# A change to a kernel

A Trainium2 kernel in raw Bass. Each change is traced through the code before it is run; then its result is given, and at the end why.

## The inputs

From the reference program:

~~~python
kernel_name = 'mk_decoder_postln_d4_seqx_r8_01f4f5'
~~~

The reference program's inputs, by name, type and shape:

~~~text
x: float32 [16, 128, 128]
ctx_1024: float32 [16, 128, 128]
mask_BxS2_bk1: bool [16, 128]
mask_BxS2_bk0: bool [16, 128]
L0_attn_Wq: float32 [128, 1024]
L0_attn_bq: float32 [1024]
L0_attn_Wkv: float32 [128, 256]
L0_attn_bkv: float32 [256]
L0_attn_Wo: float32 [1024, 128]
L0_xattn_Wq: float32 [128, 128]
L0_xattn_bq: float32 [128]
L0_xattn_Wk: float32 [128, 128]
L0_xattn_bk: float32 [128]
L0_xattn_Wv: float32 [128, 128]
L0_xattn_bv: float32 [128]
L0_xattn_Wo: float32 [128, 128]
L0_xattn_bo: float32 [128]
L0_ffn_router_w: float32 [8, 128]
L0_ffn_gate_w: float32 [8, 128, 256]
L0_ffn_gate_b: float32 [8, 256]
L0_ffn_up_w: float32 [8, 128, 256]
L0_ffn_up_b: float32 [8, 256]
L0_ffn_down_w: float32 [8, 256, 128]
L0_ffn_down_b: float32 [8, 128]
L1_attn_qkv_w: float32 [128, 384]
L1_attn_qkv_b: float32 [384]
L1_attn_proj_w: float32 [128, 128]
L1_attn_proj_b: float32 [128]
L1_attn_rel_bias: float32 [127, 16]
L1_xattn_Wq: float32 [128, 128]
L1_xattn_bq: float32 [128]
L1_xattn_Wk: float32 [128, 128]
L1_xattn_bk: float32 [128]
L1_xattn_Wv: float32 [128, 128]
L1_xattn_bv: float32 [128]
L1_xattn_Wo: float32 [128, 128]
L1_xattn_bo: float32 [128]
L1_ffn_We: float32 [8, 128, 128]
L1_ffn_be: float32 [8, 128]
L1_ffn_Wg: float32 [128, 8]
L1_ffn_bg: float32 [8]
L2_attn_W_Q: float32 [128, 128]
L2_attn_W_K: float32 [128, 128]
L2_attn_W_V: float32 [128, 128]
L2_attn_W_O: float32 [128, 128]
L2_xattn_Wq: float32 [128, 1024]
L2_xattn_Wkv: float32 [128, 2048]
L2_xattn_Wo: float32 [1024, 128]
L2_xattn_bo: float32 [128]
L2_ffn_w_gate: float32 [384, 128]
L2_ffn_w_up: float32 [384, 128]
L2_ffn_w_down: float32 [128, 384]
L3_attn_Wq: float32 [128, 128]
L3_attn_Wk: float32 [128, 128]
L3_attn_Wv: float32 [128, 128]
L3_attn_Wo: float32 [128, 128]
L3_xattn_g1: float32 [128]
L3_xattn_b1: float32 [128]
L3_xattn_g2: float32 [128]
L3_xattn_b2: float32 [128]
L3_xattn_Wq: float32 [128, 1024]
L3_xattn_Wkv: float32 [128, 2048]
L3_xattn_Wout: float32 [1024, 128]
L3_ffn_ln_gamma: float32 [128]
L3_ffn_ln_beta: float32 [128]
L3_ffn_fc1_q: int32 [128, 512]
L3_ffn_fc1_scales: float32 [1, 512]
L3_ffn_fc1_bias: float32 [512]
L3_ffn_fc2_q: int32 [512, 128]
L3_ffn_fc2_scales: float32 [4, 128]
L3_ffn_fc2_bias: float32 [128]
~~~

## The kernel

This version passes the check below. Parts that the changes do not touch are left out, as marked.

~~~python
from contextlib import ExitStack
import numpy as np
import concourse.bass as bass
from concourse import mybir
F32 = mybir.dt.float32
BF16 = mybir.dt.bfloat16
I32 = mybir.dt.int32
U8 = mybir.dt.uint8
ALU = mybir.AluOpType
ACT = mybir.ActivationFunctionType
AX = mybir.AxisListType
B, S, D = 16, 128, 128
G = 16
# ... lines 14 to 19 left out
PB = 8
PT_RING = 5
WINDOW = 64
# ... lines 23 to 25 left out
EARLY = {
    "mqa": [("q0", 6, "dve"), ("q1", 4, "dve"), ("kv", 5, "dve")],
    "h8": [("qk", 10, "act"), ("v", 5, "dve")],
    "h8p": [("qk", 10, "act"), ("v", 1, "dve")],
    "h8r": [("qk", 9, "dve"), ("v", 6, "dve")],
    "moe": [("router", 27, "dve"), ("gateT", 4, "act"), ("biases", 1, "dve")],
    "lin": [("router", 25, "dve"), ("gateT", 6, "act"), ("biases", 5, "dve")],
    "h64c": [("q0", 7, "act"), ("k0", 6, "act"), ("q1", 5, "act"), ("k1", 4, "act"), ("v0", 3, "act"), ("v1", 2, "act")],
    "h64m": [("q0", 10, "act"), ("k0", 9, "dve"), ("k1", 8, "act"), ("q1", 7, "dve"), ("k2", 6, "act"), ("k3", 5, "dve"), ("v0", 4, "act"), ("v2", 3, "dve"), ("v1", 3, "act"), ("v3", 1, "dve")],
    "ffn": [],
    "down": [],
# ... lines 37 to 42 stand in the diff
STAGES = {
    "scores": tuple(k for k in UNITS if k not in ("lin", "down")),
    "max": SOFTMAX + ("moe",),
    "negmax": ("mqa", "h64m") + H8,
    "moved": ("h64c", "h64m", "h8p"),
# ... lines 48 to 76 left out
BANKS = {
# ... lines 78 to 81 left out
    "moe": {"scores": (0, 1, 2, 3), "second": (4, 5), "use": (6, 7)},
    "lin": {"second": (4, 5), "use": (6, 7)},
    "h64c": {"scores": (0, 1, 2, 3), "second": (4,), "use": (6, 7), "values": (5,)},
    "h64m": {"scores": (0, 1, 2, 3), "second": (4,), "use": (6, 7), "values": (5,)},
    "ffn": {"scores": (0, 1, 2), "second": (3, 4), "use": (5, 6, 7)},
    "down": {"use": (6, 7)},
# ... lines 88 to 93 stand in the diff
    def __init__(self, name, kind, mask=None, ctx=False, bias=False, out_bias=False):
        self.name, self.kind, self.mask, self.ctx, self.bias, self.out_bias = name, kind, mask, ctx, bias, out_bias
LOOP_A = [
    Layer("L0_attn", "mqa", mask="causal"),
    Layer("L0_xattn", "h8", mask="causal", ctx=True, bias=True, out_bias=True),
    Layer("L0_ffn", "moe"),
# ... lines 100 to 111 left out
class Plan:
    def __init__(self, layers):
        self.layers = layers
        self.steps = [(L, b) for L in range(len(layers)) for b in range(G)]
        self.before = {s: self.steps.index((L - 1, b)) for s, (L, b) in enumerate(self.steps) if L}
        self.units, self.first, self.last = [], [], []
        for s, (L, b) in enumerate(self.steps):
# ... lines 119 to 123 left out
        for stage in LEAD:
            self.due[stage] = self.placed(stage)
        self.spread, self.choice = {}, {}
        self.masks, self.context = {}, {}
        for s, (L, b) in enumerate(self.steps):
            if self.kind(s) == "h64m" or self.kind(s) == "h64c" and b == 0:
                self.masks.setdefault(self.first[s] - 8, []).append(s)
            if self.kind(s) == "h64c":
                self.context.setdefault(self.first[s], []).append(s)
        self.early, self.after = {}, {}
        for s in range(len(self.steps)):
            for name, ahead, eng in EARLY_AHEAD if self.ahead(s) else EARLY[self.kind(s)]:
                made = self.last[self.before[s]] + self.later("take", self.before[s]) if s in self.before else -16
# ... lines 137 to 142 stand in the diff
                if name == "gateT":
                    self.choice.setdefault(at - 2, []).append(s)
            for what in self.rest(s):
                self.after.setdefault(self.last[s] + self.later(what, s), []).append((what, s))
# ... lines 147 to 158 left out
        self.at = {(s, name): u for u, (s, name, _) in enumerate(self.uses)}
        self.bank, self.prior = {}, {}
# ... lines 161 to 174 left out
        normalised = [(half, s) for half in self.after for what, s in self.after[half] if what == "normalise"]
        assert sorted(normalised) == sorted(normalised, key=lambda x: x[1])
    def placed(self, stage):
        slots, at, before = {}, -99, -99
        for m, (s, i) in enumerate(self.units):
            kind = self.kind(s)
# ... lines 181 to 188 stand in the diff
            at, before = now, at
        return slots
    def closes(self, m):
        s, i = self.units[m]
        return i % 4 == 3 if self.kind(s) in H8 + ("h64m",) else i % 2 == 1 if self.kind(s) == "h64c" else True
    def masked_by_dve(self, s):
# ... lines 195 to 200 stand in the diff
        return sum(self.kind(t) in SOFTMAX for t in range(s)) % n
    def layer(self, s):
        return self.layers[self.steps[s][0]]
    def kind(self, s):
        return self.layer(s).kind
    def next_kind(self, s):
        L = self.steps[s][0] + 1
# ... lines 208 to 223 left out
        if stage in ("pt_act", "pt_dve"):
# ... lines 225 to 227 left out
        if stage in ("values", "outs"):
# ... lines 229 to 234 left out
        return sum(self.kind(s) in STAGES[stage] for s, _ in self.units[:n + 1])
# ... lines 236 to 242 left out
        if self.kind(s) not in TURNED:
# ... lines 244 to 247 left out
def heads_view(ap, n):
    return ap.rearrange("p (n k) -> p n k", n=n)
# ... lines 250 to 257 left out
def quantised_ffn(sb, sem, w, w_in, dram, kept, scope, space, state, ident, neg_half, banks, wide, load_more, cols_of, halves=None):
# ... lines 259 to 265 left out
        return dve.tensor_reduce(to, of, axis=AX.X, op=ALU.max, apply_absolute_value=True)
# ... lines 267 to 308 left out
    CX, KV, stage, kept_halves, stored = halves
# ... lines 310 to 313 left out
    wide_full, wide_taken, fc_ready = sem("wide_full"), sem("wide_taken"), kept["fc_ready"]
# ... lines 315 to 328 left out
    def sync(sp):
        for layer in LOOP_C[1:]:
            sp.dma_start(w[layer.name][:, :], dram[layer.name]).then_inc(w_in[layer.name], 16)
# ... lines 332 to 341 left out
    def vector(dve):
        done = [5]
        def link(op):
            done[0] += 1
            op.then_inc(chain_dve, 1)
            dve.wait_ge(chain_dve, done[0])
        def scale(k):
            if k in BY_ROW:
                dve.wait_ge(top_spread, BY_ROW.index(k) + 1)
                of = top_col
            else:
                dve.wait_ge(max_all, BY_POOL.index(k) + 1)
                of = gmax[:, k:k + 1]
# ... lines 355 to 451 left out
    def tensor(pe):
# ... lines 453 to 484 left out
        for u in range(4):
            pe.wait_ge(bank_taken, N_ALL - 6 + u)
            at = cols_of["L3_xattn"][("WqT", "WkT")[u // 2]][0]
# ... lines 488 to 514 left out
    def scalar(act):
        act.activation(warm[:, 0:1], neg_half[:, 0:1], ACT.Sigmoid)
        for u in range(N_W):
            act.wait_ge(bank_full, u + 1)
            act.activation(wt[:, 3 * u:3 * u + 3, :], heads_view(banks[u][:, 0:3 * P], 3), ACT.Copy).then_inc(bank_taken, 1)
        def turned_x(t):
            act.wait_ge(bank_full, x_at[t] + 1)
            act.activation(xqt[:, t * 512:(t + 1) * 512], banks[x_at[t] % 8][:, :], ACT.Copy).then_inc(bank_taken, 1)
        def hidden(k):
            act.wait_ge(bank_full, h_at(k) + 1)
            act.activation(quarter(k), banks[h_at(k) % 8][:, :], ACT.Copy).then_inc(bank_taken, 1)
# ... lines 526 to 550 left out
        for u in range(4):
            act.wait_ge(wide_full, u + 1)
            to = (wide_q, wide_k)[u // 2]
            act.activation(to[:, 4 * (u % 2):4 * (u % 2) + 4, :], heads_view(banks[u][:, :], 4), ACT.Copy, scale=0.125 if u < 2 else 1.0).then_inc(wide_taken, 1)
        act.wait_ge(w_in["L3_xattn"], 16)
        g, e = (w["L3_xattn"][:, c:c + 1] for c in (cols_of["L3_xattn"]["g1"][0], cols_of["L3_xattn"]["b1"][0]))
        for u in range(4, N_WIDE):
            act.wait_ge(wide_full, u + 1)
            act.activation(KV[:, 4 * (u - 4):4 * (u - 4) + 4, 0, :], heads_view(banks[u][:, :], 4), ACT.Identity, scale=g, bias=e).then_inc(wide_taken, 1)
        def halves_taken(low, high):
            for i in range(low, high):
# ... lines 562 to 565 left out
                act.activation(slots[slot_of(m)][:, part_i], half_bank(i)[:, :], ACT.Copy).then_inc(wide_taken, 1)
# ... lines 567 to 585 left out
def decoder_kernel(nc, dram, out, cols):
    ctx = ExitStack()
    with ctx:
# ... lines 589 to 595 left out
        w_in = {k: sem(f"w_in_{k}") for k in cols}
        body_names = ["x_out",
# ... lines 598 to 601 left out
                      "scores_ready", "negmax_ready", "moved", "exp_done", "rsum_ready", "norm_done",
                      "second_ready", "pt_act", "pt_dve", "values_ready", "out_taken", "sums_taken", "divided",
                      "silu_done", "gate_done", "acc_done", "acc_start", "scaled", "summed",
                      "resid_ready",
                      "logits_ready", "route_exp", "route_ready",
                      "var_ready", "rstd_ready", "x_ready", "stat2_ready", "rstd2_ready", "norm2_ready",
                      "chain_dve", "chain_pool", "keymask_ready",
                      "ctx_stats", "ctx_rstd", "ctx_norm"]
        sems = {n: sem("body_" + n) for n in body_names}
        nums = sorted(x.num for x in sems.values())
        assert nums == list(range(nums[0], nums[-1] + 1))
        body_range = range(nums[0], nums[-1] + 1)
        banks = [ctx.enter_context(nc.psum_tensor(f"bank{i}", [P, 512], F32)) for i in range(8)]
        const = sb("const", [P, sum(n for _, n in cols["const"].values())])
# ... lines 616 to 621 left out
        neg_half = sb("neg_half", [P, G])
        ones = sb("ones", [P, 32])
        kept = {"wq": sb("wq", [P, 9, D]), "wr": sb("wr", [P, 9, D])}
        for name, n in (("bmax", 36), ("bscale", 36), ("binv", 36), ("xmax", B)):
            kept[name] = sb(name, [P, n])
        for name in ("chain", "wq_ready", "state_max", "fc_ready"):
            kept[name] = sem("b_" + name)
# ... lines 629 to 631 left out
        CX = first_pack[:, 0:G * D].rearrange("p (g d) -> p g d", g=G)
# ... lines 633 to 638 left out
        def load_given(sp, name, to):
            of = dram[name][0:1]
            if name == "mask_bk1":
                sp.dma_start(to[:, :], of.rearrange("a (g k) -> k (a g)", k=S), allow_slow_non_contiguous=True).then_inc(given_in[name], 16)
                return
            of = of.rearrange("a n -> (a n)").partition_broadcast(P) if name[:4] == "mask" else of.rearrange("a p n -> p (a n)")
            sp.dma_start(to[:, :, :].rearrange("p a n -> p (a n)"), of).then_inc(given_in[name], 16)
        near_in = sem("near_in")
        keys_in, values_in = ([sem(f"{n}_in{k}") for k in range(2)] for n in ("keys", "values"))
        qkv_in, bias_in, table_in, tables_ready, ones_ready = (sem(n) for n in ("qkv_in", "bias_in", "table_in", "tables_ready", "ones_ready"))
        def load_first(sp, w, given, near):
            first = LOOP_A[0].name
# ... lines 651 to 655 left out
            sp.dma_start(w[first][:, 0:a + n], dram[first][:, 0:a + n]).then_inc(qkv_in, 16)
            sp.dma_start(w[first][:, o:z + m], dram[first][:, o:z + m]).then_inc(bias_in, 16)
            sp.dma_start(const[:, e:], dram["const"][:, e:]).then_inc(table_in, 16)
            sp.dma_start(const[:, 0:e], dram["const"][:, 0:e]).then_inc(w_in["const"], 16)
            sp.dma_start(w[first][:, a + n:o], dram[first][:, a + n:o]).then_inc(w_in[first], 16)
# ... lines 661 to 664 left out
            for layer in LOOP_A[1:]:
                if layer.kind == "h64c":
                    a, n = cols[layer.name]["Wo"]
                    sp.dma_start(w[layer.name][:, a + n:], dram[layer.name][:, a + n:]).then_inc(w_in[layer.name], 16)
                    sp.dma_start(w[layer.name][:, 0:a], dram[layer.name][:, 0:a]).then_inc(w_in[layer.name], 16)
                    to, of = (x[:, a:a + n].rearrange("p (u c d) -> p u c d", u=2, c=4) for x in (w[layer.name], dram[layer.name]))
                    for j in range(4):
                        for odd in range(2):
                            for t in range(2):
                                sp.dma_start(to[32 * j:32 * j + 32, :, 2 * odd + t, :], of[64 * odd + 32 * t:64 * odd + 32 * t + 32, :, j, :]).then_inc(w_in[layer.name], 16)
                elif layer.kind == "h8p":
                    a, n = cols[layer.name]["relpos"]
                    sp.dma_start(w[layer.name][:, :], dram[layer.name][:, 0:a]).then_inc(w_in[layer.name], 16)
                    of = dram[layer.name][:, a:a + n].rearrange("p (h k) -> p h k", k=S)
                    for half in range(2):
                        rows = slice(WINDOW * half, WINDOW * half + WINDOW)
                        sp.dma_start(near[rows, :, :], of[rows, :, rows]).then_inc(near_in, 16)
                else:
                    sp.dma_start(w[layer.name][:, :], dram[layer.name]).then_inc(w_in[layer.name], 16)
# ... lines 684 to 686 left out
            sp.dma_start(kept["wq"][:, :, :].rearrange("p c d -> p (c d)"), dram["L2_ffn"]).then_inc(w_in["L2_ffn"], 16)
        def make_tables(dve, w, qpe, kpe, pair_pick):
# ... lines 689 to 695 left out
            for half in range(2):
                rows = slice(WINDOW * half, WINDOW * half + WINDOW)
# ... lines 698 to 701 left out
        def run_loop(tag, plan, w, scope, last_loop, given, ffn, down=None, space=None, wide_q=None, wide_k=None, halves=None):
# ... lines 703 to 718 left out
            if last_loop:
                KV, stage, kept_halves, stored = halves
                H = stage[:, 0, :].rearrange("p (a j k) -> p a j k", a=PB, j=2)
                V64 = space[:, 0:4096].rearrange("p (a o d) -> p a o d", a=2, o=2)
# ... lines 723 to 731 left out
            else:
                st6c = sb(tag + "st6c", [P, G, 6], scope=scope)
                mvc = sb(tag + "mvc", [P, G, 2], scope=scope)
                vec = sb(tag + "vec", [P, G], scope=scope)
                rstdc = sb(tag + "rstdc", [P, G], scope=scope)
                qpe = sb("qpe", [P, 8, S], scope=scope)
                kpe = sb("kpe", [P, S], scope=scope)
                Qs = sb(tag + "qs", [P, 2, 8, S], scope=scope)
                inv = sb(tag + "inv", [P, 2, 2, S], scope=scope)
                ends = sb(tag + "ends", [P, 4096], scope=scope)
                K64 = ends[:, 0:2048].rearrange("p (a c k) -> p a c k", a=2, c=8)
                V64 = ends[:, 2048:4096].rearrange("p (a o d) -> p a o d", a=2, o=1)
# ... lines 744 to 747 left out
                near = sb(tag + "near", [P, 16, WINDOW], scope=scope)
# ... lines 749 to 758 left out
                rank = sb(tag + "rank", [P, G, NE], scope=scope)
                pick = sb(tag + "pick", [P, G, NE], scope=scope)
# ... lines 761 to 766 stand in the diff
                gate_wide = sb(tag + "gate_wide", [P, 2, P], scope=scope)
            kinds = [layer.kind for layer in plan.layers]
            pieces = {plan.first[kinds.index("h64c") * G + 4 + 2 * k]: k for k in range(5)} if not last_loop else {}
            names = [plan.layers[L].name for L, _ in plan.steps]
            def used(eng, s, name):
                u = plan.at[s, name]
# ... lines 773 to 779 left out
            def after_reader(eng, s, name):
                wait_once(eng, *used(eng, s, name))
# ... lines 782 to 794 left out
            def wide(kind):
                return 4 * WINDOW if kind == "h8p" else 512
            def loaded(s):
                return 16 * sum(plan.ahead(t) and plan.ring(t, 2) == plan.ring(s, 2) for t in range(s + 1))
# ... lines 799 to 804 stand in the diff
                wait_once(eng, w_in["const"], 16)
            def weights(eng, s):
                wait_once(eng, w_in[names[s]], 18 * 16 if plan.kind(s) == "h64c" else 16)
# ... lines 808 to 811 left out
            def bank_of(what, k):
                return banks[plan.bank[what, k]]
            def bank_free(what, k):
                if plan.prior[what, k] is None:
                    return
                was, m = plan.prior[what, k]
                if was == "use":
                    after_reader(nc.tensor, *plan.uses[m][:2])
                    return
                kind = plan.unit(m)[2]
                if was == "values" and kind == "h64c":
                    wait_once(nc.tensor, sems["divided"], plan.count("divided", m))
                elif was == "second" and kind == "h64c":
                    wait_once(nc.tensor, sems["sums_taken"], plan.count("divided", m))
                elif was == "values":
                    wait_once(nc.tensor, sems["out_taken"], plan.count("outs", m))
                elif was == "second":
                    if plan.scaled_first(m):
                        wait_once(nc.tensor, sems["scaled"], plan.linear(plan.units[m][0]))
                        return
                    done = "acc" if kind in STAGES["acc"] else plan.copier(m)
                    wait_once(nc.tensor, sems["acc_done" if done == "acc" else done], plan.count(done, m))
                elif kind == "moe":
                    wait_once(nc.tensor, sems["gate_done"], plan.count("gate", m))
                elif kind == "ffn":
                    wait_once(nc.tensor, sems["silu_done"], plan.count("silu", m))
                elif kind in STAGES["moved"]:
                    wait_once(nc.tensor, sems["moved"], plan.count("moved", m))
                else:
                    wait_once(nc.tensor, sems["exp_done"], plan.count("exp", m))
            def probs_free(eng, n):
                before = [m for m in range(n - PB, -1, -PB) if plan.unit(m)[2] in SOFTMAX][:1]
                for m in before:
                    if plan.unit(m)[2] == "h64c":
                        m += not plan.closes(m)
                        wait_once(eng, sems["values_ready"], plan.count("values", m))
# ... lines 848 to 852 left out
            with nc.Block() as block:
                @block.sync
                def _(sp):
                    if not last_loop:
                        load_first(sp, w, given, near)
                    else:
                        ffn["sync"](sp)
                        for s in range(len(plan.steps)):
                            if plan.ahead(s):
                                m, r = plan.steps[s][1] - (G - AHEAD), plan.ring(s, 2)
                                sp.wait_ge(stored[slot_of(m)], stored_by(m + 1, slot_of(m)))
                                sp.wait_ge(sems["scores_ready"], plan.count("scores", plan.last[s - 2]))
                                sp.dma_start(KX[:, r, 0, :, :].rearrange("p c k -> p (c k)"), kept_halves[m][:, 0:1024]).then_inc(keys_in[r], 16)
                                sp.wait_ge(sems["values_ready"], plan.count("values", plan.last[s - 2]))
                                sp.dma_start(V64[:, r, 0, :], kept_halves[m][:, 1024:2048]).then_inc(values_in[r], 16)
                        for b in range(G):
                            sp.wait_ge(sems["x_ready"], (len(plan.layers) - 1) * G + b + 1)
# ... lines 870 to 872 left out
                def _(pe):
                    def open_use(s, name):
                        bank_free("use", plan.at[s, name])
                        return bank_of("use", plan.at[s, name])
                    def project(s, name):
                        kind, b = plan.kind(s), plan.steps[s][1]
                        bank = open_use(s, name)
                        if kind == "mqa":
# ... lines 881 to 887 stand in the diff
                            kv = CT
                            wait_once(pe, given_in["ctxT"], 16)
                        xt = XT[:, b, :]
# ... lines 891 to 920 left out
                        elif kind == "h64c":
                            half = int(name[1])
# ... lines 923 to 943 left out
                                    mm = pe.matmul(bank[:, j * 256:(j + 1) * 256], wide_k[:, 2 * i + j, :], KV[:, b, :, :].rearrange("p a k -> p (a k)"), start=True, stop=True)
                            else:
                                mm = pe.matmul(bank[:, :], KV[:, b, i // 2, :], W(s, "Wv")[:, (i % 2) * 512:(i % 2 + 1) * 512], start=True, stop=True)
# ... lines 947 to 953 stand in the diff
                            ffn["halves_left"](pe)
                        bank_free("scores", n)
                        if kind == "h64m":
                            after_reader(pe, s, f"q{i // 4}")
# ... lines 958 to 963 left out
                            for j in range(2):
                                for odd in range(2):
                                    rows = slice(64 * odd, 64 * odd + 64)
                                    mm = pe.matmul(heads_view(bank_of("scores", n + odd)[:, j * 256:(j + 1) * 256], 2), Q64[rows, plan.ring(s, 2), i + j, :],
                                                   KX[rows, plan.ring(s, 2), :, i + j, :], start=True, stop=True)
                                    if j == 1:
# ... lines 970 to 986 stand in the diff
                                for name, _, _ in EARLY[kind]:
                                    if name[0] != "v":
                                        after_reader(pe, s, name)
# ... lines 990 to 993 left out
                            if kind in H8:
                                pe.wait_ge(sems["masked"], (1 + sum(plan.kind(t) in H8 for t in range(s))))
                            if kind == "ffn":
                                if b == 0:
                                    weights(pe, s)
                                    wait_once(pe, kept["fc_ready"], 3)
# ... lines 1000 to 1003 left out
                        if kind in H8:
                            two = (n, n + 1)
                            bank_free("scores", n + 1)
                            if kind == "h8p":
                                for m in two:
# ... lines 1009 to 1013 left out
                                    mm.then_inc(sems["scores_ready"], 1)
# ... lines 1015 to 1018 left out
                            for m in two:
                                group = slice(32 * (i + m - n), 32 * (i + m - n) + 32)
                                pe.matmul(bank_of("scores", m)[:, :], QK[group, plan.ring(s, 2), 0, :], Kz[group, plan.ring(s, 2), :, :].rearrange("p j k -> p (j k)"),
                                          start=mask != "causal", stop=True).then_inc(sems["scores_ready"], 1)
# ... lines 1023 to 1036 left out
                        mm.then_inc(sems["scores_ready"], 1)
# ... lines 1038 to 1065 left out
                    def values(n):
                        s, i, kind, b = plan.unit(n)
                        if kind == "h64c":
                            if plan.closes(n):
# ... lines 1070 to 1077 left out
                                after_reader(pe, s, f"v{i // 2}")
                                bank_free("values", n)
                                for odd in range(2):
                                    for t in range(2):
# ... lines 1082 to 1088 stand in the diff
                        if not plan.closes(n):
                            return
                        stage = plan.copier(n)
                        if kind == "h64m":
# ... lines 1093 to 1104 left out
                        wait_once(pe, sems[stage], plan.count(stage, n))
# ... lines 1106 to 1122 left out
                        else:
                            for u in range(2):
                                for j in range(2):
                                    for c in range(2):
                                        for odd in range(2):
                                            at = 2 * u + j
# ... lines 1129 to 1178 left out
                def _(act):
                    def take(s, name):
# ... lines 1181 to 1200 left out
                        elif kind == "h64m" and name[0] == "q":
                            i = int(name[1])
                            op = act.activation(Q64[:, plan.ring(s, 2), 4 * i:4 * i + 4, :], heads_view(bank[:, :], 4), ACT.Copy)
                        elif name[0] == "q":
                            half = int(name[1])
# ... lines 1206 to 1212 stand in the diff
                        else:
                            to = plan.next_kind(s)
                            if to == "h64m":
# ... lines 1216 to 1227 left out
                    def front(n):
# ... lines 1229 to 1246 left out
                        elif kind == "moe":
                            if i == 0 and b == 0:
                                weights(act, s)
                            act.wait_ge(sems["scores_ready"], plan.count("scores", n))
# ... lines 1251 to 1256 left out
                        elif kind == "ffn":
                            act.wait_ge(sems["scores_ready"], plan.count("scores", n))
# ... lines 1259 to 1263 left out
                    def turned(n):
# ... lines 1265 to 1273 left out
                        if plan.copier(n) == "pt_act":
                            act.wait_ge(sems["second_ready"], plan.count("second", n))
                            m = plan.count("second", n) - 1
                            act.activation(PT[:, n % PT_RING, 0:wide(kind)], bank_of("second", n)[:, 0:wide(kind)], ACT.Copy).then_inc(sems["pt_act"], 1)
                    def outs(n):
# ... lines 1279 to 1282 left out
                        act.wait_ge(sems["values_ready"], plan.count("values", n))
# ... lines 1284 to 1315 left out
                def _(dve):
                    chain = [0]
                    def link(op):
                        chain[0] += 1
                        op.then_inc(sems["chain_dve"], 1)
                        dve.wait_ge(sems["chain_dve"], chain[0])
                    def take(s, name):
# ... lines 1323 to 1326 left out
                        if kind == "mqa" and name != "kv":
                            half = int(name[1])
# ... lines 1329 to 1399 left out
                    def front(n):
# ... lines 1401 to 1404 left out
                        if kind in STAGES["negmax"]:
                            heads = 2 if kind == "h64m" else 4
                            dve.wait_ge(sems["scores_ready"], plan.count("scores", n))
                            of = heads_view(bank[:, :], heads)
                            if kind in STAGES["moved"]:
                                of = heads_view(Pb[:, n % PB, 0:wide(kind)], heads)
# ... lines 1411 to 1413 left out
                                else:
                                    wait_once(dve, sems["keymask_ready"], attended(s, "h64m") + 1)
                                    add = over(key_mask[:, b % MASK_RING, :, :].rearrange("p a k -> p (a k)"), heads)
                                dve.tensor_tensor(of, heads_view(bank[:, 0:wide(kind)], heads), add, ALU.add).then_inc(sems["moved"], 1)
# ... lines 1418 to 1424 left out
                            dve.tensor_reduce(negmax[:, n % PB, 0:heads], of, axis=AX.X, op=ALU.max, negate=True).then_inc(sems["negmax_ready"], 1)
                        elif kind == "h64c":
                            wait_once(dve, sems["keymask_ready"], 1)
                            dve.wait_ge(sems["scores_ready"], plan.count("scores", n))
# ... lines 1429 to 1436 left out
                    def divide(n):
                        s, i, kind, b = plan.unit(n)
                        if kind == "h64c" and plan.closes(n):
                            k = plan.count("divided", n)
                            dve.wait_ge(sems["second_ready"], plan.count("second", n))
                            dve.reciprocal(inv[:, k % 2, :, :], heads_view(bank_of("second", n)[:, 0:2 * S], 2)).then_inc(sems["sums_taken"], 1)
                            dve.wait_ge(sems["sums_taken"], k)
                            dve.wait_ge(sems["values_ready"], plan.count("values", n))
# ... lines 1445 to 1453 left out
                    def back(n):
                        s, i, kind, b = plan.unit(n)
                        if plan.copier(n) == "pt_dve":
                            m = plan.count("second", n) - 1
                            dve.wait_ge(sems["second_ready"], m + 1)
                            dve.tensor_copy(PT[:, n % PT_RING, 0:wide(kind)], bank_of("second", n)[:, 0:wide(kind)]).then_inc(sems["pt_dve"], 1)
# ... lines 1460 to 1483 left out
                    def add_and_stats(s):
                        b, kind = plan.steps[s][1], plan.kind(s)
                        if kind in PROJECTED:
                            u = plan.at[s, "y"]
                            if plan.layer(s).out_bias:
                                dve.wait_ge(sems["resid_ready"], 1 + sum(plan.layer(t).out_bias for t in range(s)))
# ... lines 1490 to 1492 left out
                            dve.tensor_tensor(R[:, b % R_RING, :], bank_of("use", u)[:, 0:D], R[:, b % R_RING, :] if plan.layer(s).out_bias else X[:, b, :], ALU.add).then_inc(sems["proj_by_dve"], 1)
# ... lines 1494 to 1502 left out
                    def normalise(s):
                        b = plan.steps[s][1]
                        dve.wait_ge(sems["rstd_ready"], s + 1)
                        dve.tensor_scalar(X[:, b, :], R[:, b % R_RING, :], mv[:, b, 0:1], rstd[:, b:b + 1], ALU.subtract, ALU.mult).then_inc(sems["x_ready"], 1)
# ... lines 1507 to 1511 left out
                    def normalise_again(s):
                        b = plan.steps[s][1]
                        dve.wait_ge(sems["rstd2_ready"], 1 + sum(plan.affine_next(t) for t in range(s)))
                        dve.tensor_scalar(LH[:, b % R_RING, :], X[:, b, :], mv2[:, b, 0:1], rstd2[:, b:b + 1], ALU.subtract, ALU.mult).then_inc(sems["norm2_ready"], 1)
                    def context_stats(s):
                        b = plan.steps[s][1]
                        wait_once(dve, given_in["ctx"], 16)
                        link(dve.bn_stats(st6c[:, b, :], CX[:, b, :]))
                        link(dve.bn_aggr(mvc[:, b, :], st6c[:, b, :]))
                        dve.tensor_scalar(vec[:, b:b + 1], mvc[:, b, 1:2], EPS, None, ALU.add).then_inc(sems["ctx_stats"], 1)
                    def normalise_context(s):
                        b = plan.steps[s][1]
                        dve.wait_ge(sems["ctx_rstd"], b + 1)
                        dve.tensor_scalar(CX[:, b, :], CX[:, b, :], mvc[:, b, 0:1], rstdc[:, b:b + 1], ALU.subtract, ALU.mult).then_inc(sems["ctx_norm"], 1)
                    if last_loop:
                        ffn["vector"](dve)
                    else:
                        make_tables(dve, w, qpe, kpe, pair_pick)
                    for n in plan.slots():
                        if n in pieces:
                            ffn["weights"](dve, pieces[n])
                        for s in plan.context.get(n - 1, []):
                            normalise_context(s)
                        for s in plan.context.get(n, []):
                            context_stats(s)
                        for s in plan.choice.get(n - 1, []):
                            choose(s)
                        for what, s in plan.after.get(n, []):
                            if what == "stats":
                                add_and_stats(s)
                            if what == "normalise":
                                normalise(s)
                                if not last_loop and plan.next_kind(s) is None:
                                    ffn["state_max"](dve, plan.steps[s][1], sems["x_ready"], s + 1)
# ... lines 1546 to 1561 left out
                def _(pool):
                    chain = [0]
                    def link(op):
                        chain[0] += 1
                        op.then_inc(sems["chain_pool"], 1)
                        pool.wait_ge(sems["chain_pool"], chain[0])
                    def spread(s):
                        if plan.kind(s) == "h8r":
                            pool.wait_ge(sems["rope_ready"], 1 + sum(plan.kind(t) == "h8r" for t in range(s)))
# ... lines 1571 to 1580 left out
                    def start_sum(s):
# ... lines 1582 to 1584 left out
                        wait_once(pool, kept["fc_ready"], 3)
# ... lines 1586 to 1594 left out
                    def expert_sum(m):
# ... lines 1596 to 1598 left out
                        link(pool.tensor_tensor(t[:, 0:2, :], t[:, 0:2, :], t[:, 2:4, :], ALU.add))
                        link(pool.tensor_tensor(t[:, 0, :], t[:, 0, :], t[:, 1, :], ALU.add))
                        after_reader(pool, s, "biases")
                        pool.tensor_tensor(R[:, b % R_RING, :], R[:, b % R_RING, :], t[:, 0, :], ALU.add).then_inc(sems["summed"], 1)
                    def context_rstd(s):
                        b = plan.steps[s][1]
                        pool.wait_ge(sems["ctx_stats"], b + 1)
                        pool.tensor_tensor(rstdc[:, b:b + 1], vec[:, b:b + 1], neg_half[:, 0:1], ALU.pow).then_inc(sems["ctx_rstd"], 1)
                    def mask(s):
                        b = plan.steps[s][1]
                        if plan.kind(s) == "h64m":
                            if b >= MASK_RING:
                                wait_once(pool, sems["moved"], plan.count("moved", plan.last[s - MASK_RING]))
                            pool.wait_ge(given_in["mask_bk0"], 16)
# ... lines 1613 to 1627 left out
                    for n in plan.slots():
                        for s in plan.context.get(n, []):
                            context_rstd(s)
                        for what, s in plan.after.get(n, []):
                            b = plan.steps[s][1]
                            if what == "stats":
                                pool.wait_ge(sems["var_ready"], s + 1)
                                pool.tensor_tensor(rstd[:, b:b + 1], ve[:, b:b + 1], neg_half[:, 0:1], ALU.pow).then_inc(sems["rstd_ready"], 1)
                            if what == "normalise" and plan.affine_next(s):
                                pool.wait_ge(sems["stat2_ready"], 1 + sum(plan.affine_next(t) for t in range(s)))
                                pool.tensor_tensor(rstd2[:, b:b + 1], ve2[:, b:b + 1], neg_half[:, 0:1], ALU.pow).then_inc(sems["rstd2_ready"], 1)
# ... lines 1639 to 1654 left out
        with ExitStack() as scope:
# ... lines 1656 to 1660 left out
            ffn = quantised_ffn(sb, sem, w, w_in, dram, kept, scope, None, X, ident, neg_half, banks, None, None, cols)
            run_loop("a_", Plan(LOOP_A), w, scope, False, given, ffn)
        with ExitStack() as scope:
# ... lines 1664 to 1667 left out
            stage = sb("stage", [P, 2, 2048], scope=scope)
# ... lines 1669 to 1679 left out
            KV = sb("kv", [P, G, 2, S], scope=scope)
            kept_halves = nc.dram_tensor("kept_halves", (AHEAD, P, 2048), F32)
            stored = [sem(f"stored{k}") for k in range(4)]
            with ExitStack() as own:
                ffn = quantised_ffn(sb, sem, w, w_in, dram, kept, own, space, X, ident, neg_half, banks,
                                    (wide_q, wide_k, fc1, fc2, fc1_q, fc2_q, half_b2, q_in), load_context, cols, (CX, KV, stage, kept_halves, stored))
            run_loop("c_", Plan(LOOP_C), w, scope, True, given, ffn, ffn["down"], space, wide_q, wide_k, (KV, stage, kept_halves, stored))
def rope_tables():
# ... lines 1688 to 1695 left out
    rows = lambda a: np.tile(a.astype(f), (16, 1))
# ... lines 1697 to 1753 left out
def kernel(**inputs):
# ... lines 1755 to 1758 left out
    arrays, cols = {}, {}
    for name, parts in packs.items():
        cols[name], at = {}, 0
# ... lines 1762 to 1777 left out
    for name, a in arrays.items():
        dram[name] = nc.dram_tensor("in_" + name, a.shape, mybir.dt.from_np(a.dtype), kind="ExternalInput").ap()
# ... lines 1780 to 1784 left out
~~~

## The check

Each version is built for the chip and then run in the instruction-level simulator with its race detector on. The run must end, and the outputs must be finite and agree with the reference within bounds. A version can fail by a data race, a semaphore race, a deadlock, NaN or inf, wrong values, a read of memory that it has not written, or a refusal by the build. The simulator fills memory that was never written with NaN and refuses most reads of bytes that still belong to an earlier tile.

## Change 1, to the kernel above

~~~diff
--- before.py
+++ after.py
@@ -37,6 +37,7 @@
 }
 UNITS = {"down": 1, "mqa": 2, "h8": 4, "h8p": 4, "h8r": 4, "moe": 8, "lin": 2, "h64c": 4, "h64m": 8, "ffn": 2}
 H8 = ("h8", "h8p", "h8r")
+TOGETHER = {"h8": 2, "h8p": 2, "h8r": 2, "h64c": 4, "h64m": 2}
 TURNED = ("mqa", "h64m") + H8
 SOFTMAX = TURNED + ("h64c",)
 PROJECTED = SOFTMAX + ("down",)
@@ -88,6 +89,11 @@
 }
 AHEAD = 10
 EARLY_AHEAD = [("q0", 11, "act"), ("k0", 9, "dve"), ("q1", 7, "dve"), ("k1", 5, "act"), ("v2", 3, "dve"), ("v3", 1, "act")]
+KEPT = 4
+KEPT_FROM = 0
+KEPT_VALUES = 6
+KEPT_SLOT = 1
+KEPT_JOBS = ("k0", "k1", "v0", "v1")
 MASKED_BY_DVE = ("L0_attn",)
 PT_ACT = {"h8": (3,), "h8p": (3,), "h8r": (1, 2, 3)}
 class Layer:
@@ -137,6 +143,8 @@
                 if name in ("gateT", "biases"):
                     made += 2 + (name == "biases")
                 at = max(self.first[s] - ahead, made)
+                if self.made_before(s, name):
+                    at = self.made_at(s, name)
                 self.early.setdefault(at, []).append((s, name, eng))
                 if name == "qk":
                     self.spread.setdefault(at, []).append(s)
@@ -181,8 +189,8 @@
             if kind not in STAGES[stage]:
                 continue
             now = max(m - LEAD[stage].get(kind, LEAD[stage]["all"]), at, before + 1)
-            if stage == "scores" and kind in H8 + ("h64c", "h64m"):
-                now = at if i % 2 else max(now, at + 1)
+            if stage == "scores" and kind in TOGETHER:
+                now = at if i % TOGETHER[kind] else max(now, at + 1)
             now = max(now, self.when.get(m, now))
             self.when[m] = now
             slots.setdefault(now, []).append(m)
@@ -195,6 +203,17 @@
         return self.layer(s).mask == "causal" and self.layer(s).name in MASKED_BY_DVE
     def ahead(self, s):
         return self.kind(s) == "h64m" and self.steps[s][1] >= G - AHEAD
+    def kept(self, s):
+        return self.kind(s) == "h64c" and self.steps[s][1] < KEPT
+    def made_before(self, s, name):
+        b = self.steps[s][1]
+        return self.kind(s) == "h64c" and (name in KEPT_JOBS and b < KEPT or name[0] == "v" and b < KEPT_VALUES)
+    def made_at(self, s, name):
+        b = self.steps[s][1]
+        L = [layer.kind for layer in self.layers].index("lin")
+        if b >= KEPT:
+            return self.first[self.steps.index((L - 1, 3 + 6 * (b - KEPT) + 3 * int(name[1])))] + KEPT_SLOT
+        return self.first[self.steps.index((L, KEPT_FROM + 4 * b + KEPT_JOBS.index(name)))] + 0
     def later(self, what, s):
         return REST[what].get(self.kind(s), REST[what]["all"]) + (self.affine_next(s) and what in ("turn", "take"))
     def ring(self, s, n):
@@ -761,6 +780,12 @@
                 scaled_ring = ends[:, 0:1024].rearrange("p (a j d) -> p a j d", a=2, j=4)
                 pair_ring = ends[:, 1024:2048].rearrange("p (a j d) -> p a j d", a=2, j=4)
                 wsum = sb(tag + "wsum", [P, G], scope=scope)
+                a = cols["L0_ffn"]["gate_w"][0]
+                kept_context = []
+                for k in range(3):
+                    of = w["L0_ffn"][:, a + 2048 * k:a + 2048 * k + 2048]
+                    kept_context.append((of[:, 0:1024].rearrange("p (c k) -> p c k", c=8), of[:, 1024:2048]))
+                kept_context.append((qpe[:, :, :], near[:, :, :].rearrange("p a k -> p (a k)")))
                 winv = sb(tag + "winv", [P, G], scope=scope)
                 gatew = sb(tag + "gatew", [P, G, NE], scope=scope)
                 gatewT = sb(tag + "gatew_t", [P, 2, S], scope=scope)
@@ -799,6 +824,12 @@
             def stage_free(eng):
                 for k in range(2, 4):
                     wait_once(eng, stored[k], stored_by(AHEAD, k))
+            def context_keys(s):
+                if plan.kept(s):
+                    return kept_context[plan.steps[s][1]][0]
+                return K64[:, plan.ring(s, 2), :, :]
+            def context_values(s):
+                return kept_context[plan.steps[s][1]][1] if plan.kept(s) else V64[:, plan.ring(s, 2), 0, :]
             def attended(s, kind):
                 return sum(plan.kind(t) == kind for t in range(s))
             def constants_in(eng):
@@ -881,7 +912,7 @@
                             wait_once(pe, qkv_in, 16)
                         elif b == 0:
                             weights(pe, s)
-                        if name not in ("gateT", "biases") and kind != "h64m":
+                        if name not in ("gateT", "biases") and kind != "h64m" and not plan.made_before(s, name):
                             state_t_ready(pe, s)
                         kv = XT
                         if plan.layer(s).ctx and name != "q0" and name != "q1":
@@ -947,7 +978,7 @@
                         mm.then_inc(sems["proj_ready"], 1)
                     def scores(n):
                         s, i, kind, b = plan.unit(n)
-                        if kind in H8 + ("h64c", "h64m") and i % 2:
+                        if kind in TOGETHER and i % TOGETHER[kind]:
                             return
                         bank = bank_of("scores", n)
                         if last_loop and n == 0 + UNITS["down"] * G:
@@ -970,17 +1001,20 @@
                                         mm.then_inc(sems["scores_ready"], 1)
                             return
                         if kind == "h64c":
-                            after_reader(pe, s, f"q{i // 2}")
-                            after_reader(pe, s, f"k{i // 2}")
-                            bank_free("scores", n + 1)
-                            for j in range(4):
-                                c = 2 * i + j
-                                for odd in range(2):
-                                    rows = slice(64 * odd, 64 * odd + 64)
-                                    mm = pe.matmul(bank_of("scores", n + odd)[:, j * S:(j + 1) * S], K64[rows, plan.ring(s, 2), c, :], Qs[rows, plan.ring(s, 2), c, :],
-                                                   start=True, stop=True)
-                                    if j == 3:
-                                        mm.then_inc(sems["scores_ready"], 1)
+                            for half in range(2):
+                                after_reader(pe, s, f"q{half}")
+                                after_reader(pe, s, f"k{half}")
+                                m = n + 2 * half
+                                bank_free("scores", m)
+                                bank_free("scores", m + 1)
+                                for j in range(4):
+                                    c = 4 * half + j
+                                    for odd in range(2):
+                                        rows = slice(64 * odd, 64 * odd + 64)
+                                        mm = pe.matmul(bank_of("scores", m + odd)[:, j * S:(j + 1) * S], context_keys(s)[rows, c, :], Qs[rows, plan.ring(s, 2), c, :],
+                                                       start=True, stop=True)
+                                        if j == 3:
+                                            mm.then_inc(sems["scores_ready"], 1)
                             return
                         if i == 0:
                             if kind in SOFTMAX:
@@ -1082,7 +1116,7 @@
                                         for j in range(4):
                                             d = 64 * (4 * (i - 1) + 2 * j + odd) + 32 * t
                                             c = 2 * odd + t
-                                            mm = pe.matmul(bank_of("values", n)[32 * j:32 * j + 32, c * S:(c + 1) * S], V64[:, plan.ring(s, 2), 0, d:d + 32],
+                                            mm = pe.matmul(bank_of("values", n)[32 * j:32 * j + 32, c * S:(c + 1) * S], context_values(s)[:, d:d + 32],
                                                            Pb[:, (n - 1 + odd) % PB, j * S:(j + 1) * S], start=True, stop=True)
                                 mm.then_inc(sems["values_ready"], 1)
                             return
@@ -1206,7 +1240,10 @@
                             op = act.activation(Qs[:, plan.ring(s, 2), 4 * half:4 * half + 4, :], heads_view(bank[:, :], 4), ACT.Copy, scale=0.125)
                         elif kind == "h64c" and name[0] == "k":
                             half = int(name[1])
-                            op = act.activation(K64[:, plan.ring(s, 2), 4 * half:4 * half + 4, :], heads_view(bank[:, :], 4), ACT.Copy)
+                            op = act.activation(context_keys(s)[:, 4 * half:4 * half + 4, :], heads_view(bank[:, :], 4), ACT.Copy)
+                        elif kind == "h64c" and name[0] == "v":
+                            half = int(name[1])
+                            op = act.activation(context_values(s)[:, half * 512:(half + 1) * 512], bank[:, :], ACT.Copy)
                         elif name[0] == "v":
                             i = int(name[1])
                             op = act.activation(V64[:, plan.ring(s, 2), i // 2, (i % 2) * 512:(i % 2 + 1) * 512], bank[:, :], ACT.Copy)
~~~

### Trace

1. The diff, in order.
 - `TOGETHER` is new: 4 for "h64c", 2 for the H8 kinds and "h64m".
 - `KEPT=4`, `KEPT_FROM=0`, `KEPT_VALUES=6`, `KEPT_SLOT=1` and `KEPT_JOBS` are new.
 - The slots of some "h64c" k and v jobs move.
 - `placed` puts four h64c scores in one slot.
 - `kept`, `made_before` and `made_at` are new.
 - `kept_context` aliases three pieces of `w["L0_ffn"]`, plus `qpe` and `near`.
 - `context_keys` and `context_values` select the buffer.
 - `project` skips `state_t_ready` for the moved jobs.
 - `scores` for h64c issues four units over four banks.
 - `values` reads `context_values`.
 - ScalarE's `take` writes the selected buffers.

2. New slots. For b=0 the four jobs go to the first slots of lin steps 0 to 3. For b=2 they go to steps 8 to 11, and for b=3 to steps 12 to 15. For b=4, `3 + 6*(b - KEPT) + 3*int(name[1])` gives steps 3 and 6 of the layer before lin, and for b=5 it gives steps 9 and 12, each plus slot 1. All indices are below G=16. The earliest h64c job in PE's program therefore becomes v0 of b=4, and no longer a job of b=0.

3. `placed`. For h64c unit 0, `now = max(now, at + 1)`, say A. Units 1, 2 and 3 take `now = at = A`. The next step's unit 0 gets at least A+1. `scores` returns for i=1,2,3 and handles all four at i=0. Four `scores_ready` increments are made, in the order m, m+1, m+2, m+3, so the counts by unit still agree.

4. Scores banks. h64c owns `"scores": (0, 1, 2, 3)`. Half 0 uses n and n+1, half 1 uses n+2 and n+3, and each gets `bank_free` before its matmuls. Each matmul has 128 columns of fp32, four to a 2 KiB bank, with `start=True, stop=True`. The two `odd` values go to different banks. Could PE block on `moved` of unit n-1 while VectorE waits for later PE work? That depends on `LEAD`, which is in left-out lines. The printed lines show no cycle.

5. Shapes. `of[:, 0:1024]` becomes [P,8,128] and `of[:, 1024:2048]` is [P,1024]. `context_keys(s)[:, 4*half:4*half+4, :]` is [P,4,128], matching `heads_view(bank, 4)`. The value destination is 512 wide, matching a bank. `qpe` is [P,8,S] and `near` is 16*64=1024 wide. Nothing is allocated. ScalarE may read PSUM and write SBUF.

6. `kept_context` 0 to 2 lie over `gate_w`, `up_w` and `down_w`, last read by PE in the moe layer. Are those reads done before ScalarE writes? `front` for moe makes ScalarE wait `act.wait_ge(sems["scores_ready"], plan.count("scores", n))` for every moe unit. The writes come in lin, afterwards on the same queue and after a `proj_ready` from later PE work. ScalarE also calls `weights(act, s)` at moe b=0, which orders the load DMA. This one closes.

7. `kept_context[3]` is written at lin steps 12 to 15. `qpe` and `near` serve the mqa and h8p layers. The h8p layer's name is in left-out lines. If those layers precede lin, their scores are consumed before this point. Nothing printed contradicts that.

8. `V64` for b=4 and 5. It is `ends[:, 2048:4096]`, while lin's `scaled_ring` and `pair_ring` use `ends[:, 0:2048]`. The halves are disjoint. `ring(s, 2)` gives the two steps different slots. Steps b=2 and 3 no longer use `V64`, so an early write destroys nothing of theirs. Some other aliases of `ends` are not printed.

9. Sources of the moved matmuls. For k and v, `kv = CT` goes with `wait_once(pe, given_in["ctxT"], 16)`, so dropping `state_t_ready` removes no needed wait for the `CT` operand. The other operand is the h64c layer's weights. What orders their load before PE reads them? The project code has `elif b == 0: weights(pe, s)`, and `weights` waits for `w_in[names[s]]` at 18*16 for h64c. The condition is on b, not on the first job issued.

10. By hand, at first[(L-1, 3)]+1 PE runs `project(s, "v0")` for b=4. The branch is skipped because b=4. The next are v1 of b=4 at step 6, v0 of b=5 at step 9 and v1 of b=5 at step 12. Only at lin step 0 does k0 of b=0 call `weights`. Four projections read `Wv` of the h64c pack with no printed wait on its 18 DMAs. Before the change q0 of b=0, 7 slots ahead, came first and its wait covered every later job in PE order.

11. Could another wait order it? PE waits on earlier layers' `w_in`, but these are other semaphores. The load loop issues `LOOP_A[1:]` on one SP queue, and the Trainium skill (DMA: Bandwidth & Descriptors) states that completion is not FIFO per issuing engine and that only the completion semaphore at its full count orders a read. The waits of the moe and h8 layers prove nothing about h64c's bytes. `ctxT` is also a separate DMA. Lines of the h64c branch of `project` are left out, but the diff does not touch them, and the passing code had no need of a second wait there.

12. ScalarE's copy of these jobs waits for PE only, so it adds no order between the DMA and the PE read. In time the loads probably landed long before, so the values would likely be right, yet nothing orders the two accesses.

13. Weighing. Banks, shapes and the aliases close on printed lines, while the lead times and any ring guard in `take` are unseen. The missing weight wait for b=4 and b=5 holds on every schedule and is met before the relocated K/V buffers are read. The forecast is a data race between the h64c weight DMAs and PE's early value projections. The remaining doubt is a wait inside left-out lines.

Verdict before the run: it fails with a data race (chance of passing: 35 in 100).

### Result

The version failed with a data race.

~~~text
RaceCondition: Single-core race (core 0)
READ(w_L2_xattn) without proper synchronization with prior op WRITE(w_L2_xattn) that updates w_in_L2_xattn to 32, but this READ only waited on w_in_L2_xattn >= 0. The prior op is SDMA packets on HWDGE queue of SP (qSPDynamicHW) engines 0,1,2,3,4,5,6,7,8,9,10,11,12,13,14,15 (#19 on engine 0).
Prior Instruction I-71 :  SP DMACopy out=[dt.float32@w_L2_xattn_set:[[4224, 128], [1, 3072]]] in=[dt.float32@in_L2_xattn_set:[[4224, 128], [1, 3072]]] queue=qSPDynamicHW mode=Copy oob_is_err=True cce_op=AluOpType.bypass single_packet=False ant_dge_precooked=True  update:S[w_in_L2_xattn]+=16
Current Instruction I-4410 :  PE Matmult wait:S[body_proj_by_act]>=120 out=[dt.float32@bank6_set:[[512, 128], [1, 512]]] in=[dt.float32@w_L2_xattn_set+2048:[[4224, 128], [1, 512]], dt.float32@ctx_t_set+512:[[2048, 128], [1, 128]]] start_tensor_calc=True stop_tensor_calc=True tile_size=(128, 128) tile_position=(0, 0)  update:S[body_proj_ready]++1
~~~

## Trying a fix

Steps 9 to 11 found this fault. `READ(w_L2_xattn)` is I-4410, an early v matmul reading 512 weight columns and `ctx_t`; its wait on `w_in_L2_xattn` is 0, while DMA I-71 brings that semaphore to 32. The moved jobs need the full 18*16 from `weights`; `made_before` identifies them where PE reads.

~~~diff
--- before.py
+++ after.py
@@ -911,5 +911,5 @@
                         if kind == "mqa":
                             wait_once(pe, qkv_in, 16)
-                        elif b == 0:
+                        elif b == 0 or plan.made_before(s, name):
                             weights(pe, s)
                         if name not in ("gateT", "biases") and kind != "h64m" and not plan.made_before(s, name):
~~~

Before its first relocated v matmul PE now waits for all 18 loads of the h64c pack. SP issues those loads without a printed wait on PE's work, so the wait should end, and it covers every later job in PE order. No count or allocation changes. What remains is doubt about faults hidden behind this one: the reuse of `qpe` and `near` if a layer after lin still reads them, and the ring guards in the left-out part of `take`. Chance of passing: 77 in 100.

The patched version deadlocked.

~~~text
DeadlockException: Deadlock detected!
simulate(): machine quiescent with 30 timeline(s) still parked — deadlock:
  core 0 I-11406: parked on SemWait { wait: SyncWait { sync_type: semaphore, id: 114, ant_name: Some("body_proj_ready"), wait_mode: sem_ge_imm, wait_value: Some(499), wait_reg: None }, receive_overhead_ns: 8 }
  core 0 I-11408: parked on DeviceAcquire { device: Engine { engine: Activation, component: WAIT_STAGE }, role: OTHER, parts: DeviceParts { mask: 65535, mode: 0 } }
  core 0 I-11410: parked on DeviceAcquire { device: Engine { engine: Activation, component: WAIT_STAGE }, role: OTHER, parts: DeviceParts { mask: 65535, mode: 0 } }
  core 0 I-11412: parked on DeviceAcquire { device: Engine { engine: Activation, component: WAIT_STAGE }, role: OTHER, parts: DeviceParts { mask: 65535, mode: 0 } }
[cut]
~~~

### A second try, on top of the first

The race is gone, and a deadlock that it hid shows. The message, which is cut, has ScalarE instruction I-11406 parked on `body_proj_ready` 499, so PE is blocked before that projection. The rewritten `scores` issues four units in the slot of unit 0 and there already needs `after_reader` of q1 and k1; before the change unit 2 asked for these later. From b=4 on k1 is no longer in `kept`, and `EARLY` makes it only 4 slots ahead. Likely the left-out lead puts `scores` before that job, so PE waits for a copy of a matmul behind it. q1, at 5, passed for b=0 to 3, where k1 was made in lin. A repair has to project k1 before the joint scores; 8 ahead keeps its place among a step's four slots.

~~~diff
--- before.py
+++ after.py
@@ -31,5 +31,5 @@
     "moe": [("router", 27, "dve"), ("gateT", 4, "act"), ("biases", 1, "dve")],
     "lin": [("router", 25, "dve"), ("gateT", 6, "act"), ("biases", 5, "dve")],
-    "h64c": [("q0", 7, "act"), ("k0", 6, "act"), ("q1", 5, "act"), ("k1", 4, "act"), ("v0", 3, "act"), ("v1", 2, "act")],
+    "h64c": [("k1", 8, "act"), ("q0", 7, "act"), ("k0", 6, "act"), ("q1", 5, "act"), ("v0", 3, "act"), ("v1", 2, "act")],
     "h64m": [("q0", 10, "act"), ("k0", 9, "dve"), ("k1", 8, "act"), ("q1", 7, "dve"), ("k2", 6, "act"), ("k3", 5, "dve"), ("v0", 4, "act"), ("v2", 3, "dve"), ("v1", 3, "act"), ("v3", 1, "dve")],
     "ffn": [],
~~~

All four q and k jobs now lie at least 5 slots ahead, so the joint scores should find them already projected. A shift by one step of four slots leaves the steady load on the two use banks as it was. `K64` has two ring slots, and the scores of the step two before likely precede the new k1 on PE. The lead is unseen, and a bank cycle through `moved` would survive this patch. Chance of passing: 66 in 100.

The patched version passed the check.

With both patches the check passes. It confirms the weight wait and that k1 at 8 slots ahead ends the deadlock; the patched version was not run on a chip. The patch cures both faults and keeps the joint scores and the moved jobs, but gives up the later slot of k1. That `scores` precedes k1 is a guess at left-out leads, as is "q1, at 5, passed for b=0 to 3": no message shows it.

## Why change 1 failed

The first rule is in the message and in the Trainium skill (DMA: Bandwidth & Descriptors): a read of DMA-written bytes needs the full completion count. Before the change q0 of b=0 came first on PE, and its wait covered every later h64c job.

The second rule concerns program order. An engine may wait only for work that does not need a later instruction of its own queue. Before the change units 0 and 2 stood in separate scores slots, so the second half's q1 and k1 could be projected after the first half's scores. Joining the units in one slot moved the need for k1 forward, but not its projection. That this is the cycle rests on the repair's pass, since the leads are left out.

On a chip nothing orders the pair either, so stale weights could be read. The load is issued much earlier and would likely have landed; not run.

The trace in hindsight. The forecast was right about the first fault. Steps 9 and 10 decided it. Step 11 rested on left-out lines of the h64c branch holding no wait; the message's `>= 0` settles that. Step 12 on ScalarE's waits, step 4 on `LEAD` and step 7 on layer order also leaned on unprinted lines.

The trace named no second fault. Step 4 asked whether PE could block on `moved`, but did not ask whether q1 and k1 are projected before the joint scores. Step 13 said that the aliases close on printed lines, which is more than steps 7 and 8 had found: step 7 left the layer order open, and step 8 the other aliases of `ends`. The patched version keeps the four-bank scores, the `kept_context` aliases and the early `V64` writes of b=4 and b=5, on which steps 7 and 8 left questions open, and it passes the check with them.

To carry over. When jobs are moved earlier in a kernel whose load wait is tied to an index such as `b == 0`, find which job now comes first on that engine and check that it still meets the wait for the full completion count. When several units are joined in one slot, check also that no input of the last unit depends on an instruction that stands later in the queue of the engine that issues the joined units.
